# Feed-forward matmuls on split fp16 operands with bf16 weights, an on-device weight check that selects the path, and quantise and high-part work redistributed across engines

A Trainium2 kernel in raw Bass, reviewed for correctness before it was run.

## The reference

~~~python
import numpy as np
import jax
import jax.numpy as jnp
def _softmax(x, axis=-1):
    return jax.nn.softmax(x, axis=axis)
def _gelu(x):
    return jax.nn.gelu(x, approximate=True)
def _silu(x):
    return jax.nn.silu(x)
def _sigmoid(x):
    return jax.nn.sigmoid(x)
def _layernorm(x, axis=-1, eps=1e-05):
    m = jnp.mean(x, axis=axis, keepdims=True)
    v = jnp.var(x, axis=axis, keepdims=True)
    return (x - m) / jnp.sqrt(v + eps)
def _scatter_add(tgt, idx, src, axis=0):
    return tgt.at[idx].add(src)
def _segment_sum(src, seg, n):
    return jax.ops.segment_sum(src, seg, n)
kernel_name = 'mk_xattn_ffn_d1_seqx_r8_c3c947'
def setup_inputs(seed: int=0):
    np.random.seed(seed)
    _w = jnp.asarray
    def _rec_inputs():
        import jax
        import jax.numpy as jnp
        _rk = jax.random.key(seed)
        x = 0.000341 + 1 * jax.random.normal(jax.random.fold_in(_rk, 1), (16, 128, 256), jnp.float32)
        _lenS = 128 - jax.random.randint(jax.random.fold_in(_rk, 7), (16,), 0, max(1, 128 // 4) + 1, jnp.int32)
        _lenS2 = 128 - jax.random.randint(jax.random.fold_in(_rk, 8), (16,), 0, max(1, 128 // 4) + 1, jnp.int32)
        _ctx_2048P = jax.random.normal(jax.random.fold_in(_rk, 11), (16, 16, 256), jnp.float32)
        _ctx_2048c = jax.random.dirichlet(jax.random.fold_in(_rk, 511), 0.3 * jnp.ones((16,), jnp.float32), (16, 128))
        _ctx_2048t = jnp.einsum('bsk,bkd->bsd', _ctx_2048c, _ctx_2048P)
        _ctx_2048t = _ctx_2048t * jax.lax.rsqrt(jnp.mean(jnp.square(_ctx_2048t)) + 1e-12) * 0.953939
        ctx_2048 = -1.47943e-05 + 1.00017 * (_ctx_2048t + 0.3 * jax.random.normal(jax.random.fold_in(_rk, 611), (16, 128, 256), jnp.float32))
        return (x, ctx_2048)
    x, ctx_2048 = _rec_inputs()
    def _L0_xattn_setup():
        import jax, jax.numpy as jnp
        import numpy as np
        def _wkv(time_decay, time_first, k, v):
            w = -jnp.exp(time_decay)
            u = time_first
            B, T, C = k.shape
            aa = jnp.zeros((B, C), dtype=k.dtype)
            bb = jnp.zeros((B, C), dtype=k.dtype)
            pp = jnp.full((B, C), -1e+38, dtype=k.dtype)
            def step(carry, kv_t):
                aa, bb, pp = carry
                kt, vt = kv_t
                ww = u + kt
                q = jnp.maximum(pp, ww)
                e1 = jnp.exp(pp - q)
                e2 = jnp.exp(ww - q)
                y_t = (e1 * aa + e2 * vt) / (e1 * bb + e2)
                ww2 = pp + w
                q2 = jnp.maximum(ww2, kt)
                e1b = jnp.exp(ww2 - q2)
                e2b = jnp.exp(kt - q2)
                new_carry = (e1b * aa + e2b * vt, e1b * bb + e2b, q2)
                return (new_carry, y_t)
            ks = jnp.transpose(k, (1, 0, 2))
            vs = jnp.transpose(v, (1, 0, 2))
            _, ys = jax.lax.scan(step, (aa, bb, pp), (ks, vs))
            return jnp.transpose(ys, (1, 0, 2))
        key = jax.random.key(seed)
        k1, k2, k3, k4 = jax.random.split(key, 4)
        B, T, C = (8, 128, 256)
        return {'batch_size': B, 'seq_len': T, 'embedding_dim': C, 'time_decay': jax.random.normal(k1, (C,), dtype=jnp.float32), 'time_first': jax.random.normal(k2, (C,), dtype=jnp.float32), 'k': jax.random.normal(k3, (B, T, C), dtype=jnp.float32), 'v': jax.random.normal(k4, (B, T, C), dtype=jnp.float32)}
    _L0_xattn_all = _L0_xattn_setup()
    _L0_xattn_in = {k: v for k, v in _L0_xattn_all.items() if k in ('time_decay', 'time_first')}
    del _L0_xattn_all
    def _L0_ffn_setup():
        import jax, jax.numpy as jnp
        import numpy as np
        D_MODEL = 256
        D_FF = 1024
        BATCH = 4
        SEQ = 256
        MAX_EXP = 4
        NUM_BITS = 8
        C_CHUNKS = 2
        SCALE = 0.1
        def _pow2_ternary(key, out_dim, in_dim, max_exp):
            k1, k2 = jax.random.split(key)
            t = jax.random.randint(k1, (out_dim, in_dim), -1, 2).astype(jnp.float32)
            e = jax.random.randint(k2, (out_dim, in_dim), 0, max_exp + 1).astype(jnp.float32)
            return t * jnp.exp2(-e)
        def _lookup_act(h):
            total_bits = NUM_BITS * C_CHUNKS
            qmax = 2 ** (total_bits - 1) - 1
            qmin = -2 ** (total_bits - 1)
            q = jnp.clip(jnp.round(h / SCALE), qmin, qmax)
            return jax.nn.gelu(q * SCALE)
        key = jax.random.key(seed)
        kx, k1, k2 = jax.random.split(key, 3)
        x = jax.random.normal(kx, (BATCH, SEQ, D_MODEL), dtype=jnp.float32)
        W1 = _pow2_ternary(k1, D_FF, D_MODEL, MAX_EXP)
        W2 = _pow2_ternary(k2, D_MODEL, D_FF, MAX_EXP)
        return {'x': x, 'W1': W1, 'W2': W2}
    _L0_ffn_all = _L0_ffn_setup()
    _L0_ffn_in = {k: v for k, v in _L0_ffn_all.items() if k in ('W1', 'W2')}
    del _L0_ffn_all
    return {'x': x, 'ctx_2048': ctx_2048, 'L0_xattn_time_decay': _L0_xattn_in['time_decay'], 'L0_xattn_time_first': _L0_xattn_in['time_first'], 'L0_ffn_W1': _L0_ffn_in['W1'], 'L0_ffn_W2': _L0_ffn_in['W2']}
def reference(x, ctx_2048, L0_xattn_time_decay, L0_xattn_time_first, L0_ffn_W1, L0_ffn_W2):
    import jax
    import jax.numpy as jnp
    def _L0_xattn_ref(batch_size, seq_len, embedding_dim, time_decay, time_first, k, v):
        import jax, jax.numpy as jnp
        import numpy as np
        def _wkv(time_decay, time_first, k, v):
            w = -jnp.exp(time_decay)
            u = time_first
            B, T, C = k.shape
            aa = jnp.zeros((B, C), dtype=k.dtype)
            bb = jnp.zeros((B, C), dtype=k.dtype)
            pp = jnp.full((B, C), -1e+38, dtype=k.dtype)
            def step(carry, kv_t):
                aa, bb, pp = carry
                kt, vt = kv_t
                ww = u + kt
                q = jnp.maximum(pp, ww)
                e1 = jnp.exp(pp - q)
                e2 = jnp.exp(ww - q)
                y_t = (e1 * aa + e2 * vt) / (e1 * bb + e2)
                ww2 = pp + w
                q2 = jnp.maximum(ww2, kt)
                e1b = jnp.exp(ww2 - q2)
                e2b = jnp.exp(kt - q2)
                new_carry = (e1b * aa + e2b * vt, e1b * bb + e2b, q2)
                return (new_carry, y_t)
            ks = jnp.transpose(k, (1, 0, 2))
            vs = jnp.transpose(v, (1, 0, 2))
            _, ys = jax.lax.scan(step, (aa, bb, pp), (ks, vs))
            return jnp.transpose(ys, (1, 0, 2))
        assert seq_len <= 128
        return _wkv(time_decay, time_first, k, v)
    def _L0_ffn_ref(x, W1, W2):
        import jax, jax.numpy as jnp
        import numpy as np
        D_MODEL = 256
        D_FF = 1024
        BATCH = 4
        SEQ = 256
        MAX_EXP = 4
        NUM_BITS = 8
        C_CHUNKS = 2
        SCALE = 0.1
        def _pow2_ternary(key, out_dim, in_dim, max_exp):
            k1, k2 = jax.random.split(key)
            t = jax.random.randint(k1, (out_dim, in_dim), -1, 2).astype(jnp.float32)
            e = jax.random.randint(k2, (out_dim, in_dim), 0, max_exp + 1).astype(jnp.float32)
            return t * jnp.exp2(-e)
        def _lookup_act(h):
            total_bits = NUM_BITS * C_CHUNKS
            qmax = 2 ** (total_bits - 1) - 1
            qmin = -2 ** (total_bits - 1)
            q = jnp.clip(jnp.round(h / SCALE), qmin, qmax)
            return jax.nn.gelu(q * SCALE)
        h = jnp.einsum('bsd,fd->bsf', x, W1)
        a = _lookup_act(h)
        return jnp.einsum('bsf,df->bsd', a, W2)
    x = x + _L0_xattn_ref(16, 128, 256, L0_xattn_time_decay, L0_xattn_time_first, _layernorm(x, axis=-1), ctx_2048)
    x = x + _L0_ffn_ref(_layernorm(x, axis=-1), L0_ffn_W1, L0_ffn_W2)
    return x
_drawn_inputs = setup_inputs
def setup_inputs(seed=0):
    import zlib
    import numpy as np
    out = dict(_drawn_inputs(seed))
    spreads = {}
    factors = {}
    for name, (base, spread) in spreads.items():
        noise = np.random.default_rng([zlib.crc32(name.encode()), seed]).standard_normal(out[name].shape)
        drawn = base * np.exp(spread * noise) if base else spread * noise
        out[name] = jnp.asarray(drawn.astype(out[name].dtype))
    for name, factor in factors.items():
        out[name] = (out[name] * factor).astype(out[name].dtype)
    return out
~~~

## The kernel before

This version passed the check below.

~~~python
from contextlib import ExitStack
import concourse.bass as bass
from concourse import mybir
P = 128
EPS = 1e-5
Q_SCALE = 0.1
Q_MAX = 32767.0
Q_MIN = -32768.0
ALU = mybir.AluOpType
ACT = mybir.ActivationFunctionType
F32 = mybir.dt.float32
I16 = mybir.dt.int16
def build_wkv_ffn(nc, x, ctx_v, time_decay, time_first, w1, w2, out):
    NB, T, C = x.shape
    F = w1.shape[0]
    CH = C // P
    FT = F // P
    GB = 4
    G = NB // GB
    GT = GB * T
    assert T == P and GT == 512 and CH == 2 and w2.shape == (C, F)
    A_BUF = 4
    Q_BUF = 3
    with ExitStack() as ctx:
        def sb(name, shape, dt=F32):
            return ctx.enter_context(nc.sbuf_tensor(name, shape, dt))
        def psum(name, shape):
            return ctx.enter_context(nc.psum_tensor(name, shape, F32))
        def sem(name):
            return ctx.enter_context(nc.semaphore(name))
        ident = sb("ident", [P, P])
        xs = sb("xs", [P, NB, C])
        vs = sb("vs", [P, NB, C])
        e_nat = sb("e_nat", [P, NB, C])
        ev_nat = sb("ev_nat", [P, NB, C])
        w1_nat = sb("w1_nat", [P, FT, C])
        w2_nat = sb("w2_nat", [P, CH, F])
        w1T = sb("w1T", [P, CH, F])
        w2T = sb("w2T", [P, FT, C])
        par = sb("par", [P, 2, CH])
        par_t = sb("par_t", [P, 3, CH])
        decay = sb("decay", [P, CH])
        em = sb("em", [P, CH])
        eu = sb("eu", [P, CH])
        keep = sb("keep", [P, 2 * GT])
        decay_row = sb("decay_row", [P, CH, 2 * GT])
        minus_half = sb("minus_half", [P, GB])
        st1 = sb("st1", [P, NB, 6])
        mv1 = sb("mv1", [P, NB, 2])
        ve1 = sb("ve1", [P, NB])
        rstd1 = sb("rstd1", [P, NB])
        nmr1 = sb("nmr1", [P, NB])
        st2 = sb("st2", [P, NB, 6])
        mv2 = sb("mv2", [P, NB, 2])
        ve2 = sb("ve2", [P, NB])
        rstd2 = sb("rstd2", [P, NB])
        state = sb("state", [P, CH, 2, GB, T])
        ee = sb("ee", [P, CH, 2, GB, T])
        numden = sb("numden", [P, 2, CH, GB, T])
        log_den = sb("log_den", [P, CH * GT])
        rden = sb("rden", [P, CH * GT])
        newton = sb("newton", [P, CH * GT])
        y_neg = sb("y_neg", [P, CH, GT])
        z = sb("z", [P, GB, C])
        zT = sb("zT", [P, 2, CH, GT])
        hq = sb("hq", [P, Q_BUF, GT], I16)
        act = sb("act", [P, A_BUF, GT])
        out_sb = sb("out_sb", [P, 2, GB, C])
        ps_wkv = psum("ps_wkv", [P, 2, GT])
        ps_yz = psum("ps_yz", [P, 2, GT])
        ps_h = psum("ps_h", [P, 2, GT])
        ps_o = psum("ps_o", [P, GB, C])
        x_in = [sem(f"x_in{g}") for g in range(G)]
        v_in = [sem(f"v_in{g}") for g in range(G)]
        par_in = sem("par_in")
        w1_in = sem("w1_in")
        w2_in = sem("w2_in")
        out_done = [sem(f"out_done{p}") for p in range(2)]
        consts_filled = sem("consts_filled")
        ident_ready = sem("ident_ready")
        par_steps = sem("par_steps")
        signs_ready = sem("signs_ready")
        coeffs_ready = sem("coeffs_ready")
        decay_ready = sem("decay_ready")
        stats1 = sem("stats1")
        aggr1 = sem("aggr1")
        var1_ready = sem("var1_ready")
        rstd1_ready = sem("rstd1_ready")
        nmr1_ready = sem("nmr1_ready")
        e_ready = sem("e_ready")
        ev_ready = sem("ev_ready")
        wkv_turned = sem("wkv_turned")
        scanned = sem("scanned")
        ee_ready = sem("ee_ready")
        numden_ready = sem("numden_ready")
        log_ready = sem("log_ready")
        rden_ready = sem("rden_ready")
        newton_ready = sem("newton_ready")
        y_ready = sem("y_ready")
        y_turned = sem("y_turned")
        x1_ready = sem("x1_ready")
        stats2 = sem("stats2")
        aggr2 = sem("aggr2")
        var2_ready = sem("var2_ready")
        rstd2_ready = sem("rstd2_ready")
        z_ready = sem("z_ready")
        z_turned = sem("z_turned")
        zT_ready = sem("zT_ready")
        w_turned = sem("w_turned")
        w_copied = sem("w_copied")
        h_ready = sem("h_ready")
        hq_ready = sem("hq_ready")
        act_ready = sem("act_ready")
        act_used = sem("act_used")
        sum_ready = sem("sum_ready")
        V, S, PL, PE = nc.vector, nc.scalar, nc.gpsimd, nc.tensor
        ps_free = [ps_h[:, 0, :], ps_h[:, 1, :],
                   ps_o[:, 0:2, :].rearrange("p b c -> p (b c)"), ps_o[:, 2:4, :].rearrange("p b c -> p (b c)")]
        def weight_step(n):
            if n < 4:
                h, q = n // 2, n % 2
                src = [w1_nat[:, 4 * q + i, h * P:(h + 1) * P] for i in range(4)]
                return src, w1T[:, h, 4 * q * P:(4 * q + 4) * P]
            m = n - 4
            src = [w2_nat[:, d, (2 * m + i) * P:(2 * m + i + 1) * P] for i in range(2) for d in range(CH)]
            return src, w2T[:, 2 * m:2 * m + 2, :].rearrange("p f c -> p (f c)")
        block = ctx.enter_context(nc.Block())
        @block.sync
        def _(sp):
            for g in range(G):
                b = slice(g * GB, (g + 1) * GB)
                sp.dma_start(xs[:, b, :], x[b].rearrange("b t c -> t b c")).then_inc(x_in[g], 16)
                if g == 0:
                    sp.dma_start(par[:, 0, :], time_decay.rearrange("(h p) -> p h", p=P),
                                 allow_slow_non_contiguous=True).then_inc(par_in, 16)
                    sp.dma_start(par[:, 1, :], time_first.rearrange("(h p) -> p h", p=P),
                                 allow_slow_non_contiguous=True).then_inc(par_in, 16)
                sp.dma_start(vs[:, b, :], ctx_v[b].rearrange("b t c -> t b c")).then_inc(v_in[g], 16)
                if g == 0:
                    sp.dma_start(w1_nat[:], w1.rearrange("(f p) c -> p f c", p=P)).then_inc(w1_in, 16)
                    sp.dma_start(w2_nat[:], w2.rearrange("(d p) f -> p d f", p=P)).then_inc(w2_in, 16)
            for g in range(G):
                sp.wait_ge(sum_ready, g + 1)
                sp.dma_start(out[g * GB:(g + 1) * GB].rearrange("b t c -> t b c"),
                             out_sb[:, g % 2]).then_inc(out_done[g % 2], 16)
            for p in range(2):
                sp.wait_ge(out_done[p], 16 * (G // 2))
        @block.gpsimd
        def _(pool):
            PL.memset(ident[:], 0.0).then_inc(consts_filled, 1)
            PL.memset(minus_half[:], -0.5).then_inc(consts_filled, 1)
            pool.wait_ge(consts_filled, 2)
            PL.affine_select(out=ident[:], in_=ident[:], compare_op=ALU.not_equal, fill=1.0, base=0,
                             pattern=[[-1, P]], channel_multiplier=1).then_inc(ident_ready, 1)
            def root1(g):
                b = slice(g * GB, (g + 1) * GB)
                pool.wait_ge(var1_ready, g + 1)
                PL.tensor_tensor(rstd1[:, b], ve1[:, b], minus_half[:], ALU.pow).then_inc(rstd1_ready, 1)
            def times_v(g):
                b = slice(g * GB, (g + 1) * GB)
                pool.wait_ge(e_ready, g + 1)
                pool.wait_ge(v_in[g], 16)
                PL.tensor_tensor(ev_nat[:, b, :], e_nat[:, b, :], vs[:, b, :], ALU.mult).then_inc(ev_ready, 1)
            def root2(g):
                b = slice(g * GB, (g + 1) * GB)
                pool.wait_ge(var2_ready, g + 1)
                PL.tensor_tensor(rstd2[:, b], ve2[:, b], minus_half[:], ALU.pow).then_inc(rstd2_ready, 1)
            root1(0)
            times_v(0)
            for g in range(1, G):
                root1(g)
            for g in range(1, G):
                times_v(g)
            for g in range(G):
                root2(g)
        @block.scalar
        def _(a):
            def coefficients():
                a.wait_ge(par_in, 32)
                S.activation(par_t[:, 0, :], par[:, 0, :], ACT.Exp).then_inc(par_steps, 1)
                a.wait_ge(par_steps, 1)
                S.activation(decay[:], par_t[:, 0, :], ACT.Exp, scale=-1.0).then_inc(coeffs_ready, 1)
                a.wait_ge(signs_ready, 2)
                S.activation(em[:], par_t[:, 1, :], ACT.Exp, scale=-1.0).then_inc(coeffs_ready, 1)
                S.activation(eu[:], par_t[:, 2, :], ACT.Exp).then_inc(coeffs_ready, 1)
            def exp_k(g):
                a.wait_ge(nmr1_ready, g + 1)
                for b in range(g * GB, (g + 1) * GB):
                    last = S.activation(e_nat[:, b, :], xs[:, b, :], ACT.Exp,
                                        scale=rstd1[:, b:b + 1], bias=nmr1[:, b:b + 1])
                last.then_inc(e_ready, 1)
            def scaled_copy(g, h):
                a.wait_ge(scanned, CH * g + h + 1)
                if g == 0 and h == 0:
                    a.wait_ge(coeffs_ready, 3)
                if g >= 1:
                    a.wait_ge(numden_ready, CH * (g - 1) + h + 1)
                S.activation(ee[:, h].rearrange("p a b t -> p (a b t)"),
                             ps_wkv[:].rearrange("p a n -> p (a n)"), ACT.Copy,
                             scale=eu[:, h:h + 1]).then_inc(ee_ready, 1)
            def reciprocal_guess(g):
                a.wait_ge(numden_ready, CH * (g + 1))
                S.activation(log_den[:], numden[:, 1].rearrange("p h b t -> p (h b t)"),
                             ACT.Ln).then_inc(log_ready, 1)
                a.wait_ge(log_ready, g + 1)
                if g >= 1:
                    a.wait_ge(newton_ready, 2 * g)
                S.activation(rden[:], log_den[:], ACT.Exp, scale=-1.0).then_inc(rden_ready, 1)
            def weights(n):
                a.wait_ge(w_turned, n + 1)
                S.activation(weight_step(n)[1], ps_free[n % 4], ACT.Copy).then_inc(w_copied, 1)
            def copy_z(g):
                a.wait_ge(z_turned, g + 1)
                if g >= 2:
                    a.wait_ge(h_ready, FT * (g - 1))
                S.activation(zT[:, g % 2].rearrange("p h t -> p (h t)"),
                             ps_yz[:].rearrange("p a n -> p (a n)"), ACT.Copy).then_inc(zT_ready, 1)
            def gelu(g, f):
                n = FT * g + f
                a.wait_ge(hq_ready, n + 1)
                if n >= A_BUF:
                    a.wait_ge(act_used, n - A_BUF + 1)
                S.activation(act[:, n % A_BUF], hq[:, n % Q_BUF], ACT.Gelu_apprx_tanh,
                             scale=Q_SCALE).then_inc(act_ready, 1)
            coefficients()
            exp_k(0)
            scaled_copy(0, 0)
            exp_k(1)
            scaled_copy(0, 1)
            for n in range(4):
                weights(n)
            reciprocal_guess(0)
            for n in range(4, 8):
                weights(n)
            exp_k(2)
            exp_k(3)
            copy_z(0)
            for g in range(G):
                for f in range(FT):
                    gelu(g, f)
                    if g + 1 < G:
                        if f in (0, 1):
                            scaled_copy(g + 1, f)
                        if f == 4:
                            reciprocal_guess(g + 1)
                if g + 1 < G:
                    copy_z(g + 1)
        @block.vector
        def _(v):
            def statistics1(g):
                v.wait_ge(x_in[g], 16)
                for b in range(g * GB, (g + 1) * GB):
                    last = V.bn_stats(st1[:, b, :], xs[:, b, :])
                last.then_inc(stats1, 1)
                v.wait_ge(stats1, g + 1)
                for b in range(g * GB, (g + 1) * GB):
                    last = V.bn_aggr(mv1[:, b, :], st1[:, b, :])
                last.then_inc(aggr1, 1)
                v.wait_ge(aggr1, g + 1)
                b = slice(g * GB, (g + 1) * GB)
                V.tensor_scalar(ve1[:, b], mv1[:, b, 1], EPS, None, ALU.add).then_inc(var1_ready, 1)
            def shift1(g):
                b = slice(g * GB, (g + 1) * GB)
                v.wait_ge(rstd1_ready, g + 1)
                V.scalar_tensor_tensor(out=nmr1[:, b], in0=mv1[:, b, 0], scalar=-1.0, in1=rstd1[:, b],
                                       op0=ALU.mult, op1=ALU.mult).then_inc(nmr1_ready, 1)
            def signs():
                v.wait_ge(par_in, 32)
                V.tensor_scalar(par_t[:, 1, :], par[:, 1, :], 0.0, None, ALU.max).then_inc(signs_ready, 1)
                V.tensor_scalar(par_t[:, 2, :], par[:, 1, :], 0.0, None, ALU.min).then_inc(signs_ready, 1)
            def decay_rows():
                V.memset(keep[:], 1.0).then_inc(decay_ready, 1)
                v.wait_ge(decay_ready, 1)
                V.memset(keep[:].rearrange("p (n t) -> p n t", t=T)[:, :, 0:1], 0.0).then_inc(decay_ready, 1)
                v.wait_ge(decay_ready, 2)
                v.wait_ge(coeffs_ready, 3)
                for h in range(CH):
                    V.tensor_scalar(decay_row[:, h, :], keep[:], decay[:, h:h + 1], None,
                                    ALU.mult).then_inc(decay_ready, 1)
                v.wait_ge(decay_ready, 4)
            def scan(g, h):
                v.wait_ge(wkv_turned, CH * g + h + 1)
                V.tensor_tensor_scan(state[:, h].rearrange("p a b t -> p (a b t)"), decay_row[:, h, :],
                                     ps_wkv[:].rearrange("p a n -> p (a n)"), 0.0,
                                     ALU.mult, ALU.add).then_inc(scanned, 1)
            def combine(g, h):
                v.wait_ge(scanned, CH * g + h + 1)
                v.wait_ge(ee_ready, CH * g + h + 1)
                for a in range(2):
                    V.scalar_tensor_tensor(out=numden[:, a, h, :, 1:T], in0=state[:, h, a, :, 0:T - 1],
                                           scalar=em[:, h:h + 1], in1=ee[:, h, a, :, 1:T],
                                           op0=ALU.mult, op1=ALU.add)
                V.scalar_tensor_tensor(out=numden[:, :, h, :, 0], in0=state[:, h, :, :, 0],
                                       scalar=em[:, h:h + 1], in1=ee[:, h, :, :, 0],
                                       op0=ALU.mult, op1=ALU.add).then_inc(numden_ready, 1)
            def newton_step(g):
                v.wait_ge(rden_ready, g + 1)
                V.tensor_tensor(newton[:], numden[:, 1].rearrange("p h b t -> p (h b t)"), rden[:],
                                ALU.mult).then_inc(newton_ready, 1)
                v.wait_ge(newton_ready, 2 * g + 1)
                V.scalar_tensor_tensor(out=newton[:], in0=newton[:], scalar=2.0, in1=rden[:],
                                       op0=ALU.subtract, op1=ALU.mult).then_inc(newton_ready, 1)
            def divide(g):
                v.wait_ge(newton_ready, 2 * g + 2)
                if g >= 1:
                    v.wait_ge(y_turned, g)
                V.tensor_tensor(y_neg[:].rearrange("p h t -> p (h t)"),
                                numden[:, 0].rearrange("p h b t -> p (h b t)"), newton[:],
                                ALU.mult).then_inc(y_ready, 1)
            def add_attention(g):
                b = slice(g * GB, (g + 1) * GB)
                v.wait_ge(y_turned, g + 1)
                V.tensor_tensor(xs[:, b, :].rearrange("p b c -> p (b c)"),
                                xs[:, b, :].rearrange("p b c -> p (b c)"),
                                ps_yz[:].rearrange("p a n -> p (a n)"), ALU.subtract).then_inc(x1_ready, 1)
            def statistics2(g):
                v.wait_ge(x1_ready, g + 1)
                for b in range(g * GB, (g + 1) * GB):
                    last = V.bn_stats(st2[:, b, :], xs[:, b, :])
                last.then_inc(stats2, 1)
                v.wait_ge(stats2, g + 1)
                for b in range(g * GB, (g + 1) * GB):
                    last = V.bn_aggr(mv2[:, b, :], st2[:, b, :])
                last.then_inc(aggr2, 1)
                v.wait_ge(aggr2, g + 1)
                b = slice(g * GB, (g + 1) * GB)
                V.tensor_scalar(ve2[:, b], mv2[:, b, 1], EPS, None, ALU.add).then_inc(var2_ready, 1)
            def normalise2(g):
                v.wait_ge(rstd2_ready, g + 1)
                if g >= 1:
                    v.wait_ge(z_turned, g)
                for i in range(GB):
                    b = g * GB + i
                    last = V.tensor_scalar(z[:, i, :], xs[:, b, :], mv2[:, b, 0:1], rstd2[:, b:b + 1],
                                           ALU.subtract, ALU.mult)
                last.then_inc(z_ready, 1)
            def quantise(g, f):
                n = FT * g + f
                v.wait_ge(h_ready, n + 1)
                if n >= Q_BUF:
                    v.wait_ge(act_ready, n - Q_BUF + 1)
                V.tensor_scalar(hq[:, n % Q_BUF], ps_h[:, n % 2, :], 1.0 / Q_SCALE, None,
                                ALU.mult).then_inc(hq_ready, 1)
            def add_ffn(g):
                b = slice(g * GB, (g + 1) * GB)
                v.wait_ge(act_used, FT * (g + 1))
                if g >= 2:
                    v.wait_ge(out_done[g % 2], 16 * (g // 2))
                V.tensor_tensor(out_sb[:, g % 2].rearrange("p b c -> p (b c)"),
                                xs[:, b, :].rearrange("p b c -> p (b c)"),
                                ps_o[:].rearrange("p b c -> p (b c)"), ALU.add).then_inc(sum_ready, 1)
            statistics1(0)
            signs()
            shift1(0)
            decay_rows()
            statistics1(1)
            scan(0, 0)
            shift1(1)
            combine(0, 0)
            scan(0, 1)
            combine(0, 1)
            statistics1(2)
            shift1(2)
            newton_step(0)
            divide(0)
            statistics1(3)
            shift1(3)
            add_attention(0)
            statistics2(0)
            normalise2(0)
            for g in range(G):
                for f in range(FT):
                    quantise(g, f)
                    if g + 1 < G:
                        if f in (0, 1):
                            scan(g + 1, f)
                        if f in (2, 3):
                            combine(g + 1, f - 2)
                        if f == 5:
                            newton_step(g + 1)
                            divide(g + 1)
                        if f == 6:
                            add_attention(g + 1)
                            statistics2(g + 1)
                        if f == 7:
                            normalise2(g + 1)
                add_ffn(g)
        @block.tensor
        def _(pe):
            def turn_wkv(g, h):
                u = CH * g + h
                if u >= 1:
                    pe.wait_ge(scanned, u)
                    pe.wait_ge(ee_ready, u)
                pe.wait_ge(ev_ready, g + 1)
                for a, src in enumerate((ev_nat, e_nat)):
                    for i in range(GB):
                        last = PE.transpose(ps_wkv[:, a, i * T:(i + 1) * T],
                                            src[:, g * GB + i, h * P:(h + 1) * P], ident[:])
                last.then_inc(wkv_turned, 1)
            def turn_weights(n):
                if n == 0:
                    pe.wait_ge(w1_in, 16)
                if n == 4:
                    pe.wait_ge(w2_in, 16)
                if n >= 4:
                    pe.wait_ge(w_copied, n - 3)
                for i, src in enumerate(weight_step(n)[0]):
                    last = PE.transpose(ps_free[n % 4][:, i * P:(i + 1) * P], src, ident[:])
                last.then_inc(w_turned, 1)
            def turn_y(g):
                pe.wait_ge(y_ready, g + 1)
                if g >= 1:
                    pe.wait_ge(zT_ready, g)
                for i in range(GB):
                    for h in range(CH):
                        lo = (i % 2) * C + h * P
                        last = PE.transpose(ps_yz[:, i // 2, lo:lo + P],
                                            y_neg[:, h, i * T:(i + 1) * T], ident[:])
                last.then_inc(y_turned, 1)
            def turn_z(g):
                pe.wait_ge(x1_ready, g + 1)
                pe.wait_ge(z_ready, g + 1)
                for h in range(CH):
                    for i in range(GB):
                        last = PE.transpose(ps_yz[:, h, i * T:(i + 1) * T],
                                            z[:, i, h * P:(h + 1) * P], ident[:])
                last.then_inc(z_turned, 1)
            def hidden(g, f):
                n = FT * g + f
                if f == 0:
                    pe.wait_ge(zT_ready, g + 1)
                if n == 0:
                    pe.wait_ge(w_copied, 8)
                if n >= 2:
                    pe.wait_ge(hq_ready, n - 1)
                for h in range(CH):
                    last = PE.matmul(ps_h[:, n % 2, :], w1T[:, h, f * P:(f + 1) * P], zT[:, g % 2, h, :],
                                     start=(h == 0), stop=(h == CH - 1))
                last.then_inc(h_ready, 1)
            def project(g, f):
                n = FT * g + f
                if f == 0 and g >= 1:
                    pe.wait_ge(sum_ready, g)
                pe.wait_ge(act_ready, n + 1)
                for i in range(GB):
                    last = PE.matmul(ps_o[:, i, :], act[:, n % A_BUF, i * T:(i + 1) * T], w2T[:, f, :],
                                     start=(f == 0 and i % 2 == 0), stop=(f == FT - 1),
                                     skip_group_check=True)
                last.then_inc(act_used, 1)
            pe.wait_ge(ident_ready, 1)
            turn_wkv(0, 0)
            for n in range(4):
                turn_weights(n)
            turn_wkv(0, 1)
            for n in range(4, 8):
                turn_weights(n)
            turn_y(0)
            turn_z(0)
            LAG = 2
            for g in range(G):
                for f in range(FT):
                    hidden(g, f)
                    if g + 1 < G:
                        if f in (0, 1):
                            turn_wkv(g + 1, f)
                        if f == 6:
                            turn_y(g + 1)
                    n = FT * g + f
                    if f >= LAG:
                        project(g, f - LAG)
                for f in range(FT - LAG, FT):
                    project(g, f)
                if g + 1 < G:
                    turn_z(g + 1)
_INS = ["x", "ctx_2048", "L0_xattn_time_decay", "L0_xattn_time_first", "L0_ffn_W1", "L0_ffn_W2"]
def kernel(**inputs):
    import numpy as _np
    import concourse.bacc as _bacc
    from concourse import mybir as _mybir
    from concourse.bass_utils import run_bass_kernel_spmd as _run
    nc = _bacc.Bacc("TRN2", target_bir_lowering=False, num_devices=1)
    arrays, args = {}, []
    for name in _INS:
        a = _np.ascontiguousarray(inputs[name])
        arrays[f"in_{name}"] = a
        args.append(nc.dram_tensor(f"in_{name}", a.shape, _mybir.dt.from_np(a.dtype), kind="ExternalInput").ap())
    shape = arrays["in_x"].shape
    args.append(nc.dram_tensor("out_dram", shape, _mybir.dt.float32, kind="ExternalOutput").ap())
    build_wkv_ffn(nc, *args)
    r = _run(nc, [arrays], core_ids=[0])
    return r.results[0]["out_dram"]
~~~

## The change

The fp32 matmuls of the feed-forward become pairs of 16-bit matmuls: each activation is scaled and split into an fp16 high part and an fp16 remainder, and the power-of-two ternary weights are held exactly in bf16. The vector engine compares the rounded weights with the fp32 ones, the tensor engine sums the mismatches and loads the count, and a branch takes the fp32 path if any weight is inexact. Quantising is shared between the scalar and vector engines, and the high parts between GpSimd and the vector engine, with one semaphore per producer. Dropping `vs` and multiplying into `ev_nat` in place makes room for the new buffers.

~~~diff
--- before.py
+++ after.py
@@ -9,8 +9,14 @@
 ALU = mybir.AluOpType
 ACT = mybir.ActivationFunctionType
 F32 = mybir.dt.float32
 I16 = mybir.dt.int16
+I32 = mybir.dt.int32
+F16 = mybir.dt.float16
+BF16 = mybir.dt.bfloat16
+Z_SCALE = 2048.0
+A_SCALE = 16.0
+AX_X = mybir.AxisListType.X
 def build_wkv_ffn(nc, x, ctx_v, time_decay, time_first, w1, w2, out):
     NB, T, C = x.shape
     F = w1.shape[0]
     CH = C // P
@@ -20,8 +26,13 @@
     GT = GB * T
     assert T == P and GT == 512 and CH == 2 and w2.shape == (C, F)
     A_BUF = 4
     Q_BUF = 3
+    LAG = 3
+    POOL_HIGH = (1, 3, 5, 7)
+    ACT_QUANT = (0, 2, 4, 6)
+    def done_by(owned, n):
+        return sum(m % FT in owned for m in range(n + 1))
     with ExitStack() as ctx:
         def sb(name, shape, dt=F32):
             return ctx.enter_context(nc.sbuf_tensor(name, shape, dt))
         def psum(name, shape):
@@ -29,15 +40,20 @@
         def sem(name):
             return ctx.enter_context(nc.semaphore(name))
         ident = sb("ident", [P, P])
         xs = sb("xs", [P, NB, C])
-        vs = sb("vs", [P, NB, C])
+        ev_nat = sb("ev_nat", [P, NB, C])
         e_nat = sb("e_nat", [P, NB, C])
-        ev_nat = sb("ev_nat", [P, NB, C])
         w1_nat = sb("w1_nat", [P, FT, C])
         w2_nat = sb("w2_nat", [P, CH, F])
         w1T = sb("w1T", [P, CH, F])
         w2T = sb("w2T", [P, FT, C])
+        w1Tb = sb("w1Tb", [P, CH, F], BF16)
+        w2Tb = sb("w2Tb", [P, FT, C], BF16)
+        differs = sb("differs", [P, 2, GT], BF16)
+        n_differs = sb("n_differs", [P, 8])
+        ones = sb("ones", [P, 1])
+        inexact = sb("inexact", [1, 1], I32)
         par = sb("par", [P, 2, CH])
         par_t = sb("par_t", [P, 3, CH])
         decay = sb("decay", [P, CH])
         em = sb("em", [P, CH])
@@ -62,10 +78,14 @@
         newton = sb("newton", [P, CH * GT])
         y_neg = sb("y_neg", [P, CH, GT])
         z = sb("z", [P, GB, C])
         zT = sb("zT", [P, 2, CH, GT])
+        zT_hi = sb("zT_hi", [P, 2, CH, GT], F16)
+        zT_lo = sb("zT_lo", [P, 2, CH, GT], F16)
         hq = sb("hq", [P, Q_BUF, GT], I16)
         act = sb("act", [P, A_BUF, GT])
+        act_hi = sb("act_hi", [P, A_BUF, GT], F16)
+        act_lo = sb("act_lo", [P, A_BUF, GT], F16)
         out_sb = sb("out_sb", [P, 2, GB, C])
         ps_wkv = psum("ps_wkv", [P, 2, GT])
         ps_yz = psum("ps_yz", [P, 2, GT])
         ps_h = psum("ps_h", [P, 2, GT])
@@ -107,10 +127,20 @@
         z_turned = sem("z_turned")
         zT_ready = sem("zT_ready")
         w_turned = sem("w_turned")
         w_copied = sem("w_copied")
+        w_rounded = sem("w_rounded")
+        w_compared = sem("w_compared")
+        differs_summed = sem("differs_summed")
+        inexact_ready = sem("inexact_ready")
+        zT_hi_ready = sem("zT_hi_ready")
+        zT_lo_ready = sem("zT_lo_ready")
+        hi_by_pool = sem("hi_by_pool")
+        hi_by_dve = sem("hi_by_dve")
+        act_lo_ready = sem("act_lo_ready")
         h_ready = sem("h_ready")
-        hq_ready = sem("hq_ready")
+        hq_by_dve = sem("hq_by_dve")
+        hq_by_act = sem("hq_by_act")
         act_ready = sem("act_ready")
         act_used = sem("act_used")
         sum_ready = sem("sum_ready")
         V, S, PL, PE = nc.vector, nc.scalar, nc.gpsimd, nc.tensor
@@ -119,12 +149,15 @@
         def weight_step(n):
             if n < 4:
                 h, q = n // 2, n % 2
                 src = [w1_nat[:, 4 * q + i, h * P:(h + 1) * P] for i in range(4)]
-                return src, w1T[:, h, 4 * q * P:(4 * q + 4) * P]
+                f = slice(4 * q * P, (4 * q + 4) * P)
+                return src, w1T[:, h, f], w1Tb[:, h, f], 1.0
             m = n - 4
             src = [w2_nat[:, d, (2 * m + i) * P:(2 * m + i + 1) * P] for i in range(2) for d in range(CH)]
-            return src, w2T[:, 2 * m:2 * m + 2, :].rearrange("p f c -> p (f c)")
+            f = slice(2 * m, 2 * m + 2)
+            return (src, w2T[:, f, :].rearrange("p f c -> p (f c)"),
+                    w2Tb[:, f, :].rearrange("p f c -> p (f c)"), A_SCALE)
         block = ctx.enter_context(nc.Block())
         @block.sync
         def _(sp):
             for g in range(G):
@@ -134,9 +167,9 @@
                     sp.dma_start(par[:, 0, :], time_decay.rearrange("(h p) -> p h", p=P),
                                  allow_slow_non_contiguous=True).then_inc(par_in, 16)
                     sp.dma_start(par[:, 1, :], time_first.rearrange("(h p) -> p h", p=P),
                                  allow_slow_non_contiguous=True).then_inc(par_in, 16)
-                sp.dma_start(vs[:, b, :], ctx_v[b].rearrange("b t c -> t b c")).then_inc(v_in[g], 16)
+                sp.dma_start(ev_nat[:, b, :], ctx_v[b].rearrange("b t c -> t b c")).then_inc(v_in[g], 16)
                 if g == 0:
                     sp.dma_start(w1_nat[:], w1.rearrange("(f p) c -> p f c", p=P)).then_inc(w1_in, 16)
                     sp.dma_start(w2_nat[:], w2.rearrange("(d p) f -> p d f", p=P)).then_inc(w2_in, 16)
             for g in range(G):
@@ -148,9 +181,10 @@
         @block.gpsimd
         def _(pool):
             PL.memset(ident[:], 0.0).then_inc(consts_filled, 1)
             PL.memset(minus_half[:], -0.5).then_inc(consts_filled, 1)
-            pool.wait_ge(consts_filled, 2)
+            PL.memset(ones[:], 1.0).then_inc(consts_filled, 1)
+            pool.wait_ge(consts_filled, 3)
             PL.affine_select(out=ident[:], in_=ident[:], compare_op=ALU.not_equal, fill=1.0, base=0,
                              pattern=[[-1, P]], channel_multiplier=1).then_inc(ident_ready, 1)
             def root1(g):
                 b = slice(g * GB, (g + 1) * GB)
@@ -159,21 +193,35 @@
             def times_v(g):
                 b = slice(g * GB, (g + 1) * GB)
                 pool.wait_ge(e_ready, g + 1)
                 pool.wait_ge(v_in[g], 16)
-                PL.tensor_tensor(ev_nat[:, b, :], e_nat[:, b, :], vs[:, b, :], ALU.mult).then_inc(ev_ready, 1)
+                PL.tensor_tensor(ev_nat[:, b, :], e_nat[:, b, :], ev_nat[:, b, :], ALU.mult).then_inc(ev_ready, 1)
+            def high_part(g, f):
+                n = FT * g + f
+                pool.wait_ge(act_ready, n + 1)
+                if n >= A_BUF:
+                    pool.wait_ge(act_used, n - A_BUF + 1)
+                PL.tensor_scalar(act_hi[:, n % A_BUF], act[:, n % A_BUF], A_SCALE, 1.0,
+                                 ALU.mult, ALU.mult).then_inc(hi_by_pool, 1)
             def root2(g):
                 b = slice(g * GB, (g + 1) * GB)
                 pool.wait_ge(var2_ready, g + 1)
                 PL.tensor_tensor(rstd2[:, b], ve2[:, b], minus_half[:], ALU.pow).then_inc(rstd2_ready, 1)
             root1(0)
             times_v(0)
-            for g in range(1, G):
+            root1(1)
+            times_v(1)
+            for g in range(2, G):
                 root1(g)
-            for g in range(1, G):
+            root2(0)
+            for g in range(2, G):
                 times_v(g)
             for g in range(G):
-                root2(g)
+                for f in range(FT):
+                    if f in POOL_HIGH:
+                        high_part(g, f)
+                    if g + 1 < G and f == 6:
+                        root2(g + 1)
         @block.scalar
         def _(a):
             def coefficients():
                 a.wait_ge(par_in, 32)
@@ -207,22 +255,35 @@
                     a.wait_ge(newton_ready, 2 * g)
                 S.activation(rden[:], log_den[:], ACT.Exp, scale=-1.0).then_inc(rden_ready, 1)
             def weights(n):
                 a.wait_ge(w_turned, n + 1)
-                S.activation(weight_step(n)[1], ps_free[n % 4], ACT.Copy).then_inc(w_copied, 1)
+                _, full, _, scale = weight_step(n)
+                S.activation(full, ps_free[n % 4], ACT.Copy, scale=scale).then_inc(w_copied, 1)
             def copy_z(g):
                 a.wait_ge(z_turned, g + 1)
                 if g >= 2:
                     a.wait_ge(h_ready, FT * (g - 1))
                 S.activation(zT[:, g % 2].rearrange("p h t -> p (h t)"),
-                             ps_yz[:].rearrange("p a n -> p (a n)"), ACT.Copy).then_inc(zT_ready, 1)
+                             ps_yz[:].rearrange("p a n -> p (a n)"), ACT.Copy,
+                             scale=Z_SCALE).then_inc(zT_ready, 1)
+            def quantise(g, f):
+                n = FT * g + f
+                a.wait_ge(h_ready, n + 1)
+                if n >= Q_BUF:
+                    a.wait_ge(act_ready, n - Q_BUF + 1)
+                S.activation(hq[:, n % Q_BUF], ps_h[:, n % 2, :], ACT.Identity,
+                             scale=1.0 / (Q_SCALE * Z_SCALE)).then_inc(hq_by_act, 1)
             def gelu(g, f):
                 n = FT * g + f
-                a.wait_ge(hq_ready, n + 1)
+                if f in ACT_QUANT:
+                    a.wait_ge(hq_by_act, done_by(ACT_QUANT, n))
+                else:
+                    a.wait_ge(hq_by_dve, n + 1 - done_by(ACT_QUANT, n))
                 if n >= A_BUF:
                     a.wait_ge(act_used, n - A_BUF + 1)
                 S.activation(act[:, n % A_BUF], hq[:, n % Q_BUF], ACT.Gelu_apprx_tanh,
                              scale=Q_SCALE).then_inc(act_ready, 1)
+            S.preload_act_table_set("natural_log_exp_and_others")
             coefficients()
             exp_k(0)
             scaled_copy(0, 0)
             exp_k(1)
@@ -236,14 +297,19 @@
             exp_k(3)
             copy_z(0)
             for g in range(G):
                 for f in range(FT):
-                    gelu(g, f)
+                    if f in ACT_QUANT:
+                        quantise(g, f)
+                    if f >= 1:
+                        gelu(g, f - 1)
                     if g + 1 < G:
                         if f in (0, 1):
                             scaled_copy(g + 1, f)
                         if f == 4:
+                            S.preload_act_table_set("natural_log_exp_and_others")
                             reciprocal_guess(g + 1)
+                gelu(g, FT - 1)
                 if g + 1 < G:
                     copy_z(g + 1)
         @block.vector
         def _(v):
@@ -333,23 +399,59 @@
                     b = g * GB + i
                     last = V.tensor_scalar(z[:, i, :], xs[:, b, :], mv2[:, b, 0:1], rstd2[:, b:b + 1],
                                            ALU.subtract, ALU.mult)
                 last.then_inc(z_ready, 1)
+            def round_weights(n):
+                v.wait_ge(w_copied, n + 1)
+                _, full, rounded, scale = weight_step(n)
+                V.tensor_scalar(rounded, full, 1.0 / scale, None, ALU.mult).then_inc(w_rounded, 1)
+                v.wait_ge(w_rounded, n + 1)
+                V.scalar_tensor_tensor(out=differs[:, n % 2, :], in0=rounded, scalar=scale, in1=full,
+                                       op0=ALU.mult, op1=ALU.not_equal,
+                                       accum_out=n_differs[:, n:n + 1]).then_inc(w_compared, 1)
+            def judge_weights():
+                v.wait_ge(differs_summed, 1)
+                V.tensor_reduce(inexact[:], ps_free[0][0:1, 0:8], AX_X, ALU.add).then_inc(inexact_ready, 1)
+            def split_z(g):
+                v.wait_ge(zT_ready, g + 1)
+                if g >= 2:
+                    v.wait_ge(h_ready, FT * (g - 1))
+                flat = [t[:, g % 2].rearrange("p h t -> p (h t)") for t in (zT, zT_hi, zT_lo)]
+                V.tensor_copy(flat[1], flat[0]).then_inc(zT_hi_ready, 1)
+                v.wait_ge(zT_hi_ready, g + 1)
+                V.tensor_tensor(flat[2], flat[0], flat[1], ALU.subtract).then_inc(zT_lo_ready, 1)
+            def high_part(g, f):
+                n = FT * g + f
+                v.wait_ge(act_ready, n + 1)
+                if n >= A_BUF:
+                    v.wait_ge(act_used, n - A_BUF + 1)
+                V.tensor_scalar(act_hi[:, n % A_BUF], act[:, n % A_BUF], A_SCALE, None,
+                                ALU.mult).then_inc(hi_by_dve, 1)
+            def low_part(g, f):
+                n = FT * g + f
+                if f in POOL_HIGH:
+                    v.wait_ge(hi_by_pool, done_by(POOL_HIGH, n))
+                else:
+                    v.wait_ge(hi_by_dve, n + 1 - done_by(POOL_HIGH, n))
+                V.scalar_tensor_tensor(out=act_lo[:, n % A_BUF], in0=act[:, n % A_BUF], scalar=A_SCALE,
+                                       in1=act_hi[:, n % A_BUF], op0=ALU.mult,
+                                       op1=ALU.subtract).then_inc(act_lo_ready, 1)
             def quantise(g, f):
                 n = FT * g + f
                 v.wait_ge(h_ready, n + 1)
                 if n >= Q_BUF:
                     v.wait_ge(act_ready, n - Q_BUF + 1)
-                V.tensor_scalar(hq[:, n % Q_BUF], ps_h[:, n % 2, :], 1.0 / Q_SCALE, None,
-                                ALU.mult).then_inc(hq_ready, 1)
+                V.tensor_scalar(hq[:, n % Q_BUF], ps_h[:, n % 2, :], 1.0 / (Q_SCALE * Z_SCALE), None,
+                                ALU.mult).then_inc(hq_by_dve, 1)
             def add_ffn(g):
                 b = slice(g * GB, (g + 1) * GB)
                 v.wait_ge(act_used, FT * (g + 1))
                 if g >= 2:
                     v.wait_ge(out_done[g % 2], 16 * (g // 2))
-                V.tensor_tensor(out_sb[:, g % 2].rearrange("p b c -> p (b c)"),
-                                xs[:, b, :].rearrange("p b c -> p (b c)"),
-                                ps_o[:].rearrange("p b c -> p (b c)"), ALU.add).then_inc(sum_ready, 1)
+                V.scalar_tensor_tensor(out=out_sb[:, g % 2].rearrange("p b c -> p (b c)"),
+                                       in0=ps_o[:].rearrange("p b c -> p (b c)"), scalar=1.0 / A_SCALE,
+                                       in1=xs[:, b, :].rearrange("p b c -> p (b c)"),
+                                       op0=ALU.mult, op1=ALU.add).then_inc(sum_ready, 1)
             statistics1(0)
             signs()
             shift1(0)
             decay_rows()
@@ -364,27 +466,44 @@
             newton_step(0)
             divide(0)
             statistics1(3)
             shift1(3)
+            for n in range(4):
+                round_weights(n)
             add_attention(0)
             statistics2(0)
+            for n in range(4, 8):
+                round_weights(n)
             normalise2(0)
+            judge_weights()
+            split_z(0)
             for g in range(G):
                 for f in range(FT):
-                    quantise(g, f)
+                    if f not in ACT_QUANT:
+                        quantise(g, f)
+                    if f >= 2:
+                        if f - 2 not in POOL_HIGH:
+                            high_part(g, f - 2)
+                        low_part(g, f - 2)
                     if g + 1 < G:
                         if f in (0, 1):
                             scan(g + 1, f)
-                        if f in (2, 3):
-                            combine(g + 1, f - 2)
+                        if f in (1, 2):
+                            combine(g + 1, f - 1)
                         if f == 5:
                             newton_step(g + 1)
                             divide(g + 1)
                         if f == 6:
                             add_attention(g + 1)
                             statistics2(g + 1)
                         if f == 7:
                             normalise2(g + 1)
+                for f in (FT - 2, FT - 1):
+                    if f not in POOL_HIGH:
+                        high_part(g, f)
+                    low_part(g, f)
+                if g + 1 < G:
+                    split_z(g + 1)
                 add_ffn(g)
         @block.tensor
         def _(pe):
             def turn_wkv(g, h):
@@ -425,30 +544,57 @@
                     for i in range(GB):
                         last = PE.transpose(ps_yz[:, h, i * T:(i + 1) * T],
                                             z[:, i, h * P:(h + 1) * P], ident[:])
                 last.then_inc(z_turned, 1)
-            def hidden(g, f):
+            def ask_weights():
+                pe.wait_ge(w_compared, 8)
+                PE.matmul(ps_free[0][0:1, 0:8], ones[:], n_differs[:], start=True,
+                          stop=True).then_inc(differs_summed, 1)
+                pe.wait_ge(inexact_ready, 1)
+                return pe.value_load(inexact[0:1, 0:1])
+            def hidden(g, f, split):
                 n = FT * g + f
                 if f == 0:
-                    pe.wait_ge(zT_ready, g + 1)
-                if n == 0:
-                    pe.wait_ge(w_copied, 8)
+                    pe.wait_ge(zT_lo_ready, g + 1)
                 if n >= 2:
-                    pe.wait_ge(hq_ready, n - 1)
-                for h in range(CH):
-                    last = PE.matmul(ps_h[:, n % 2, :], w1T[:, h, f * P:(f + 1) * P], zT[:, g % 2, h, :],
-                                     start=(h == 0), stop=(h == CH - 1))
+                    if (n - 2) % FT in ACT_QUANT:
+                        pe.wait_ge(hq_by_act, done_by(ACT_QUANT, n - 2))
+                    else:
+                        pe.wait_ge(hq_by_dve, n - 1 - done_by(ACT_QUANT, n - 2))
+                weights, parts = (w1Tb, (zT_hi, zT_lo)) if split else (w1T, (zT,))
+                products = [(h, part) for h in range(CH) for part in parts]
+                for k, (h, part) in enumerate(products):
+                    last = PE.matmul(ps_h[:, n % 2, :], weights[:, h, f * P:(f + 1) * P],
+                                     part[:, g % 2, h, :], start=(k == 0), stop=(k == len(products) - 1))
                 last.then_inc(h_ready, 1)
-            def project(g, f):
+            def project(g, f, split):
                 n = FT * g + f
                 if f == 0 and g >= 1:
                     pe.wait_ge(sum_ready, g)
-                pe.wait_ge(act_ready, n + 1)
+                pe.wait_ge(act_lo_ready, n + 1)
+                weights, parts = (w2Tb, (act_hi, act_lo)) if split else (w2T, (act,))
                 for i in range(GB):
-                    last = PE.matmul(ps_o[:, i, :], act[:, n % A_BUF, i * T:(i + 1) * T], w2T[:, f, :],
-                                     start=(f == 0 and i % 2 == 0), stop=(f == FT - 1),
-                                     skip_group_check=True)
+                    for part in parts:
+                        last = PE.matmul(ps_o[:, i, :], part[:, n % A_BUF, i * T:(i + 1) * T],
+                                         weights[:, f, :],
+                                         start=(f == 0 and i % 2 == 0 and part is parts[0]),
+                                         stop=(f == FT - 1), skip_group_check=True)
                 last.then_inc(act_used, 1)
+            def feed_forward(split):
+                for g in range(G):
+                    for f in range(FT):
+                        hidden(g, f, split)
+                        if g + 1 < G:
+                            if f in (0, 1):
+                                turn_wkv(g + 1, f)
+                            if f == 6:
+                                turn_y(g + 1)
+                        if f >= LAG:
+                            project(g, f - LAG, split)
+                    for f in range(FT - LAG, FT):
+                        project(g, f, split)
+                    if g + 1 < G:
+                        turn_z(g + 1)
             pe.wait_ge(ident_ready, 1)
             turn_wkv(0, 0)
             for n in range(4):
                 turn_weights(n)
@@ -456,24 +602,13 @@
             for n in range(4, 8):
                 turn_weights(n)
             turn_y(0)
             turn_z(0)
-            LAG = 2
-            for g in range(G):
-                for f in range(FT):
-                    hidden(g, f)
-                    if g + 1 < G:
-                        if f in (0, 1):
-                            turn_wkv(g + 1, f)
-                        if f == 6:
-                            turn_y(g + 1)
-                    n = FT * g + f
-                    if f >= LAG:
-                        project(g, f - LAG)
-                for f in range(FT - LAG, FT):
-                    project(g, f)
-                if g + 1 < G:
-                    turn_z(g + 1)
+            changed = ask_weights()
+            with pe.If(changed):
+                feed_forward(split=False)
+            with pe.Else():
+                feed_forward(split=True)
 _INS = ["x", "ctx_2048", "L0_xattn_time_decay", "L0_xattn_time_first", "L0_ffn_W1", "L0_ffn_W2"]
 def kernel(**inputs):
     import numpy as _np
     import concourse.bacc as _bacc
~~~

## The check

The check is the build for the chip, then a run in the instruction-level simulator with its race detector on. The run must end, and the outputs must be finite and agree with the reference within bounds. The ways it can end:

A. it passes
B. a data race: two accesses to the same memory (SBUF, PSUM or DRAM) that nothing orders, a PSUM bank conflict among them
C. a semaphore race: a wait that different increments can meet, or an increment or clear that is not ordered with a wait and can change what the wait sees
D. deadlock or hang: instructions wait on each other for ever, whether the build finds the cycle, the simulator stops, or the run times out
E. NaN or inf turns up in an output or on the way
F. wrong values: finite, but they differ from the reference by more than the check allows
G. a read of memory that was never written or still holds another tile's data, or an access out of bounds
H. the build refuses the kernel: no space, an operand or instruction that the hardware rules do not allow, or a check of the builder such as low-precision accumulation
I. the chip stops the program with an error

## The review, before the run

**SBUF and PSUM space.** The SBUF tensors now sum to about 195.7 kB per partition, below even 192 KiB. PSUM still uses all eight banks and gains no new tensor.

**In-place `ev_nat`.** The DMA fills it under `v_in[g]`. Pool waits on that and on `e_ready`, and the tensor engine waits on `ev_ready`. The new Pool order keeps `times_v` in group order, and `root2(0)` depends on nothing behind it.

**Weight check.** `round_weights` waits `w_copied`, then its own `w_rounded`. `differs[:, n % 2]` is rewritten two steps later on the same in-order engine, after a wait on a later instruction. All eight columns of `n_differs` are written before `pe.wait_ge(w_compared, 8)`. That wait also implies `w_copied` 8, so the dropped wait in `hidden` is still covered. The sum lands in `ps_h` bank 0. DVE reads it before `inexact_ready`, and the tensor engine waits on that before `hidden(0, 0)` reuses the bank. `ones` is covered by `consts_filled` 3 and then `ident_ready`.

**`ps_h` and `hq`.** Even n is read by ACT from bank 0 and odd n by DVE from bank 1. For n=8, `hidden` waits `hq_by_act` for `done_by(ACT_QUANT, 6)` = 4. For n=7 it waits `hq_by_dve` for 6-3 = 3. Both are right, and each semaphore has one producer. Reuse of `hq` waits for `gelu(n-3)`, which ACT issues before `quantise(n)`.

**`act`, `act_hi`, `act_lo`.** Slots are n % 4. `gelu` and both `high_part` versions wait `act_used` n-3. `project` raises that only after `act_lo_ready`, which follows both reads of `act`. `low_part` gets its order through the high part.

**`zT` parts.** `split_z(g)` waits `h_ready` 8(g-1) before reusing a half. `copy_z` has the same wait, and `hidden(g-2)` had already waited for `zT_lo_ready`, so DVE's read of `zT` is finished too.

**Deadlock.** With `LAG` 3, `gelu(4)` needs `project(0)`, which issues at f=3 after `act_lo_ready` 1. DVE supplies that at f=2. `gelu(7)` needs `project(3)`, issued at f=6 before `hidden(7)`. `split_z(g+1)` comes after the last `low_part`. The last projections, `turn_z` and `copy_z` can therefore run, and `add_ffn` follows. Moving `combine` to f=1,2 is safe, because `scan(g+1, 1)` already needs `ee_ready` for h=0 through `turn_wkv`. Pool's `root2(g+1)` needs `statistics2` at f=6, which does not need Pool's f=7 item.

**Accumulation.** In `project` the start flag is set only for f=0, even i and the first part. It clears the whole bank, as the Trainium skill's PSUM page states. The odd i's first write therefore overwrites, and every low part adds. The early `stop` on the high part is harmless by the same page and sits under `skip_group_check`.

**Numerics.** `1.0 / (Q_SCALE * Z_SCALE)` is 10/2048, exact in fp32. A layer-normed value is at most 16, so 2048·z stays under 32768 and fits fp16. Two fp16 parts keep about 22 bits. A rare rounding flip costs at most about 0.1 times a weight against outputs of order tens, and the fp32 version had flips too. `w2T` carries 16 in the full path and `act_hi`/`act_lo` carry it in the split path; `add_ffn` divides once. A misread count would only select the other path, which is also correct.

**Least trusted.** The builder-facing forms around `judge_weights` and `ask_weights` cannot be closed from the code alone. They are the int32 output of an add reduction, `accum_out` on `scalar_tensor_tensor`, `value_load` with `pe.If`/`pe.Else`, and bf16 against fp16 operands in one matmul. `preload_act_table_set` belongs in the same list. A smaller doubt is whether ACT's fp32-to-int16 conversion rounds as DVE's does.

Chances: A 0.74, B 0.04, C 0.02, D 0.03, E 0.01, F 0.04, G 0.01, H 0.10, I 0.01.

Forecast: A

## The result

The version was refused by the build.

~~~text
ValueError: Not accumulating in float32! This might be a precision bug. Fix or silence `with nc.allow_low_precision(reason=...):`
  line 625, in kernel: build_wkv_ffn(nc, *args)
  line 314, in build_wkv_ffn: @block.vector
  line 477, in _: judge_weights()
  line 413, in judge_weights: V.tensor_reduce(inexact[:], ps_free[0][0:1, 0:8], AX_X, ALU.add).then_inc(inexact_ready, 1)
~~~

## The repair

A later version passed the same check. Against the failing version:

~~~diff
--- before.py
+++ after.py
@@ -52,6 +52,7 @@
         differs = sb("differs", [P, 2, GT], BF16)
         n_differs = sb("n_differs", [P, 8])
         ones = sb("ones", [P, 1])
+        n_inexact = sb("n_inexact", [1, 1])
         inexact = sb("inexact", [1, 1], I32)
         par = sb("par", [P, 2, CH])
         par_t = sb("par_t", [P, 3, CH])
@@ -410,7 +411,9 @@
                                        accum_out=n_differs[:, n:n + 1]).then_inc(w_compared, 1)
             def judge_weights():
                 v.wait_ge(differs_summed, 1)
-                V.tensor_reduce(inexact[:], ps_free[0][0:1, 0:8], AX_X, ALU.add).then_inc(inexact_ready, 1)
+                V.tensor_reduce(n_inexact[:], ps_free[0][0:1, 0:8], AX_X, ALU.add).then_inc(inexact_ready, 1)
+                v.wait_ge(inexact_ready, 1)
+                V.tensor_copy(inexact[:], n_inexact[:]).then_inc(inexact_ready, 1)
             def split_z(g):
                 v.wait_ge(zT_ready, g + 1)
                 if g >= 2:
@@ -549,7 +552,7 @@
                 pe.wait_ge(w_compared, 8)
                 PE.matmul(ps_free[0][0:1, 0:8], ones[:], n_differs[:], start=True,
                           stop=True).then_inc(differs_summed, 1)
-                pe.wait_ge(inexact_ready, 1)
+                pe.wait_ge(inexact_ready, 2)
                 return pe.value_load(inexact[0:1, 0:1])
             def hidden(g, f, split):
                 n = FT * g + f
~~~

## Which parts matter

Each of these was run through the same check:

- only the part of the repair at lines 55 to 55 (from `inexact = sb("inexact", [1, 1], I32)`) of the failing version: was refused by the build, as before
- only the part of the repair at lines 552 to 552 (from `pe.wait_ge(inexact_ready, 1)`) of the failing version: was refused by the build, as before
- the repair without its part at lines 413 to 413 (from `V.tensor_reduce(inexact[:], ps_free[0][0:1, 0:8], AX_X, ALU.add).then_`) of the failing version: was refused by the build, as before
- the repair without its part at lines 552 to 552 (from `pe.wait_ge(inexact_ready, 1)`) of the failing version: failed with a data race ("RaceCondition: Single-core race (core 0) / READ(inexact) without proper synchronization with prior op WRITE(inexact) which is DVE instruction #89, but this READ is only synchronized with DVE instructions through #88. / Prior Instruction I-539 : DVE TensorCopy wait:S[inexact_ready]>=1 out=[dt.int32@inexact_set:[[1, 1], [1, 1]]] in=[dt.float32@n_inexact_set:[[1, 1], [1, 1]]]  update:S[inexact_ready]++1")

## Why

The build stops in the vector engine's block, at this line of `judge_weights`:

`V.tensor_reduce(inexact[:], ps_free[0][0:1, 0:8], AX_X, ALU.add).then_inc(inexact_ready, 1)`

The output is declared as `inexact = sb("inexact", [1, 1], I32)`. The source is a one-by-eight slice of `ps_h`, which the `psum` helper always allocates as fp32. So this is a sum of eight floats whose destination is an integer. The builder raises "Not accumulating in float32! This might be a precision bug." The traceback runs from `kernel` through `build_wkv_ffn` and `judge_weights()` to line 413. The refusal comes while instructions are being built, so no instruction of this version ran.

The repair adds `n_inexact = sb("n_inexact", [1, 1])`, which is fp32 by default. The reduction now writes that tensor, and `V.tensor_copy(inexact[:], n_inexact[:])` converts the total to int32 as a separate instruction. The reduction keeps its source, axis and operation; only its output changes. The full repair passes, so the fp32 destination is what the builder accepts.

The runs of parts agree:

- The new tensor alone is refused as before, because the reduction still writes `inexact`.
- The changed wait alone is refused as before, because the wait belongs to the tensor engine and not to the reduction.
- The repair without the change at line 413 is refused as before. That change, with the tensor it names, is what lifts the refusal.

The wait `pe.wait_ge(inexact_ready, 2)` has nothing to do with the refusal, but the repair needs it. The reduction and the copy each increment `inexact_ready`, to 1 and then to 2. With the old wait of 1, the tensor engine may go on after the reduction, before the copy has written `inexact`. The run without this part failed with exactly that race. The read was ordered through DVE #88, while the prior write was #89, shown as the `TensorCopy` that writes `inexact`.

The line `v.wait_ge(inexact_ready, 1)` orders the copy after the reduction on the same engine. It was not removed by itself. The Trainium skill's page on VectorE perf modes says that program order alone does not make a read after a write safe on that engine, so the line should stay.

The repair removes the pattern instead of silencing the check: the sum goes into fp32 and the conversion is a separate step. For these shapes the gain is in form more than in value. A column of `n_differs` holds at most 512 per partition. The matmul over 128 partitions gives at most 65,536 per column, and eight columns give at most 524,288, which is well below 2^24. Such a count is exact in fp32. Wrapping the original line in `nc.allow_low_precision(reason=...)`, as the message offers, is not run.

The passing repair also shows that the build accepts the other unfamiliar forms: `accum_out`, `value_load`, `pe.If` with `pe.Else`, the mixed bf16 and fp16 matmuls, and `preload_act_table_set`. The evidence does not say which branch the simulator took, so it does not show that the mixed matmuls ran, nor whether the builder's check also depends on the operation being an add.

## On a chip

Probably no harm on a chip for these values: the VectorE page gives fp32 internal compute, exact for integers below 2^24, and the code bounds the count at 524,288. No run shows the int32 reduction executing in the simulator or on a chip, so this is inference (not run).

## The review in hindsight

The review named the cause but chose another letter. Its least-trusted list opens with "the int32 output of an add reduction", and H was its largest chance after A, at 0.10. The step that went wrong was leaving that item in a bundle that "cannot be closed from the code alone" and forecasting A all the same.

The bundle mixed one specific mismatch with forms that were merely unfamiliar. The mismatch could be seen in two declarations: `inexact` is `I32`, while another sum the change introduces, `accum_out` into `n_differs`, goes to fp32. An add reduction of fp32 PSUM values with an integer destination stands alone in this kernel, and it deserved far more weight than the rest of the list.

The weight-check paragraph traced only order: who writes bank 0, and which semaphore releases it. The numerics remark, "A misread count would only select the other path, which is also correct", looked at the value of the count. It did not ask whether the instruction that forms the count may write that dtype.

The ordering, slot and deadlock traces agree with the repaired version, which passes and leaves those parts unchanged apart from the `inexact_ready` handoff.

## What to carry to other kernels

When a change adds a summing reduction, compare its output dtype with fp32 before tracing any semaphore; this builder refused a `tensor_reduce` add of fp32 values into an int32 tensor even though the counts are small enough to be exact. Reduce into an fp32 tensor, convert with a separate copy, and check that the total stays below 2^24 if it must be exact. When one producer becomes two instructions that increment the same semaphore, raise the consumer's wait to the last increment and order the second instruction after the first; leaving the consumer's wait at 1 gave a data race here.
